# A change to a kernel

A Trainium2 kernel in raw Bass for eight cores. Each change is traced through the code before it is run; then its result is given, and at the end why.

## The inputs

From the reference program:

~~~python
kernel_name = 'mk_macaron_d1_jaxref_r8_61f9f3'
~~~

The reference program's inputs, by name, type and shape, before any split over the cores:

~~~text
L0_attn_hidden_states: float32 [16, 256, 256]
L0_attn_W_in: float32 [256, 1064]
L0_attn_conv_w: float32 [544, 4]
L0_attn_conv_b: float32 [544]
L0_attn_A_log: float32 [8]
L0_attn_D_skip: float32 [8]
L0_attn_dt_bias: float32 [8]
L0_attn_norm_w: float32 [512]
L0_attn_W_out: float32 [512, 256]
L0_ffn_Wg: float32 [2, 256]
L0_ffn_W0a: float32 [512, 256]
L0_ffn_b0a: float32 [512]
L0_ffn_W0b: float32 [256, 512]
L0_ffn_b0b: float32 [256]
L0_ffn_W1a: float32 [512, 256]
L0_ffn_b1a: float32 [512]
L0_ffn_W1b: float32 [256, 512]
L0_ffn_b1b: float32 [256]
~~~

## The kernel

This version passes the check below. Parts that the changes do not touch are left out, as marked.

~~~python
from contextlib import ExitStack
import numpy as np
import concourse.bass as bass
from concourse import mybir
F32 = mybir.dt.float32
BF16 = mybir.dt.bfloat16
F32R = mybir.dt.float32r
ALU = mybir.AluOpType
ACT = mybir.ActivationFunctionType
NCORES = 8
P = 128
BATCH, SEQ, D = 16, 256, 256
NSEQ = BATCH // NCORES
TOKENS = NSEQ * SEQ
TPS = SEQ // P
NTILE = NSEQ * TPS
KD = D // P
FF = 512
NEXP = 2
HT = NEXP * FF // P
NPAIR = HT // 2
DI = 512
NQ = DI // P
NH, HD = 8, 64
NS = 16
TAPS = 4
EPS = 1e-5
TC = TPS * NH
C_ROW, DT_ROW = 32, 64
BIAS_LO = 32
BC_ROWS = C_ROW + NS
W_BC, W_X, W_G, NWT = 0, 1, 1 + NQ, 1 + 2 * NQ
CONVS = 1 + NQ
Q_B0 = 0
Q_CW = Q_B0 + HT
Q_CB = Q_CW + CONVS * TAPS
Q_DS = Q_CB + CONVS
Q_NW = Q_DS + NQ
Q_DTB = Q_NW + NQ
Q_AL = Q_DTB + NH
Q_END = Q_AL + NH
K_ID = 0
K_TRI = K_ID + 4 * P
K_SUF = K_TRI + P
K_MASK = K_SUF + P
K_FIRST = K_MASK + P
K_END = K_FIRST + 1
A_LOW, A_HIGH = 60.0, 28.7
FAST = 200.0
SPLIT_BY_POOL = (6, 7)
MATRIX_BY_POOL = ((0, 0, 1), (0, 1, 0), (0, 1, 1), (1, 0, 1), (1, 1, 1))
NORMED_BY_ACT = (3,)
def artanh_series(n):
    nodes = (1 + np.cos(np.pi * (2 * np.arange(n) + 1) / (2 * n))) / 18
    r = np.sqrt(nodes)
    return [float(c) for c in np.linalg.solve(np.vander(nodes, n, increasing=True), 2 * np.arctanh(r) / r)]
NBANK = 8
PSUM_FILLS = [
# ... lines 59 to 61 left out
    [("T", 1), ("L2", 0, 1, 1), ("L2", 1, 0, 0), ("X", 0, 1), ("PX", 0, 1), ("O", 0, 0), ("CPT", 1), ("Y", 1, 0),
     ("L1", 2, 3), ("L2", 2, 1, 0)],
    [("L2", 0, 1, 0), ("L2", 1, 1, 0), ("L2", 1, 0, 1), ("DEC", 0, 1, 1), ("DT", 1), ("X", 1, 1), ("PX", 1, 1),
     ("L1", 2, 0), ("L1", 2, 2), ("O", 1, 1), ("L2", 2, 0, 1), ("L1", 3, 3), ("L2", 3, 1, 1)],
    [("L1", 1, 0), ("L2", 0, 0, 1), ("L1", 1, 2), ("X", 0, 0), ("BC", 1), ("G", 1, 0), ("DEC", 1, 1, 1), ("L1", 2, 1),
     ("Y", 1, 1), ("MS", 1, 0), ("MS", 1, 1), ("L2", 2, 0, 0), ("L1", 3, 2), ("L2", 3, 0, 0)],
    [("SB", 0), ("G", 0, 1), ("CPT", 0), ("Y", 0, 0), ("MS", 0, 0), ("MS", 0, 1)],
    [("SUM", 0), ("DEC", 0, 1, 0), ("DEC", 1, 0, 1), ("DEC", 1, 0, 0), ("T", 4), ("L1", 3, 0), ("L2", 3, 0, 1)],
    [("T", 3), ("DEC", 0, 0, 0), ("PX", 0, 0), ("HP", 0), ("Y", 0, 1), ("G", 1, 1), ("DEC", 1, 1, 0), ("T", 5),
     ("L1", 3, 1), ("L2", 3, 1, 0)],
]
def psum_places():
    return {what: (b, before) for b, fills in enumerate(PSUM_FILLS) for before, what in enumerate(fills)}
WI_PARTS = [slice(KD * P * m, KD * P * n) for m, n in ((W_BC, W_X), (W_X, W_X + 2), (W_X + 2, W_G), (W_G, W_G + 2),
                                                       (W_G + 2, NWT))]
def macaron(nc, x, wa, wb, win, wout, params, consts, wg, bout, out):
    ctx = ExitStack()
    with ctx:
        def sb(name, cols, dt=F32):
            return ctx.enter_context(nc.sbuf_tensor(name, [P, cols], dt))
        def sem(name):
            return ctx.enter_context(nc.semaphore(name))
        X = sb("X", NTILE * D)[:, :].rearrange("p (n d) -> p n d", d=D)
        n_wa, n_wb, n_wi, n_wo = NPAIR * KD * 2 * P, HT * D, NWT * KD * P, NQ * D
        WA = [sb(f"wa_{part}", n_wa, F32R) for part in ("hi", "lo")]
        WB = [sb(f"wb_{part}", n_wb, F32R) for part in ("hi", "lo")]
        WI = [sb(f"wi_{part}", n_wi, F32R) for part in ("hi", "lo")]
        wa2 = [w[:, :].rearrange("p (m k n) -> p m k n", m=NPAIR, k=KD) for w in WA]
        wb2 = [w[:, :].rearrange("p (k n) -> p k n", k=HT) for w in WB]
        wi2 = [w[:, :].rearrange("p (m k n) -> p m k n", m=NWT, k=KD) for w in WI]
        prm = sb("prm", Q_END)
        cst = sb("cst", K_END)
        ident, ident4 = cst[:, K_ID:K_ID + P], cst[:, K_ID:K_ID + 4 * P]
        bo, bias_row = sb("bo", NEXP * D), sb("bias_row", NEXP * D, F32R)
        ones_rows = sb("ones_rows", P, F32R)
        wgr = sb("wgr", NEXP * D)
        gprod = [wgr[:, D:2 * D], sb("gprod", D)[:, :]]
        ones = sb("ones", 1)
        stage_ab, stage_io = sb("stage_ab", n_wa + n_wb), sb("stage_io", n_wi + n_wo)
        st_wa, st_wb = stage_ab[:, 0:n_wa], stage_ab[:, n_wa:n_wa + n_wb]
        st_wi, st_wo = stage_io[:, 0:n_wi], stage_io[:, n_wi:n_wi + n_wo]
        def feature_major(place, at):
            return place[:, at:at + NQ * SEQ].rearrange("p (q n) -> p q n", q=NQ)
        n_f = NQ * SEQ
# ... lines 106 to 109 left out
        xt = [[sb(f"xt{s}_{part}", KD * SEQ, F32R)[:, :].rearrange("p (k n) -> p k n", k=KD) for part in ("hi", "lo")]
              for s in range(NSEQ)]
        NORMS = 3 * NSEQ
# ... lines 113 to 117 left out
        NFF = 2 * NSEQ
# ... lines 119 to 122 left out
        hid = [[sb(f"hid{s}_{part}", HT * SEQ, F32R)[:, :].rearrange("p (m n) -> p m n", m=HT) for part in ("hi", "lo")]
               for s in range(NSEQ)]
# ... lines 125 to 136 left out
        M = [sb(f"M{c}", NH * P) for c in range(TPS)]
# ... lines 138 to 143 left out
        bank = [ctx.enter_context(nc.psum_tensor(f"bank{n}", [P, 512], F32)) for n in range(NBANK)]
# ... lines 145 to 147 left out
        fills_done = [0] * NBANK
        def fill(pe, *what):
            b, before = place[what]
            assert fills_done[b] == before
            fills_done[b] += 1
            if before:
                pe.wait_ge(free[b], before)
            return bank[b], full[b]
        def filling(*what):
            b, _ = place[what]
            return bank[b], full[b]
        def filled(eng, *what):
            b, before = place[what]
            eng.wait_ge(full[b], before + 1)
            return bank[b], free[b]
        def emptied(eng, *what):
            b, before = place[what]
            eng.wait_ge(free[b], before + 1)
        s_x = [sem(f"x_in{n}") for n in range(NTILE)]
        s_wa = [sem(f"wa_in{p}") for p in range(NPAIR)]
        s_wb = [sem(f"wb_in{e}") for e in range(NEXP)]
        s_wi, s_wo, s_prm, s_id, s_cst, s_bo, s_wg, s_out = (sem(n) for n in (
            "wi_in", "wo_in", "params_in", "identity_in", "consts_in", "biases_in", "gate_in", "stored"))
        wa_split, wi_split = ([sem(f"{w}_{part}_done") for part in ("hi", "lo")] for w in ("wa", "wi"))
        wb_hi_done, wb_lo_done = sem("wb_hi_done"), [sem(f"wb_lo{e}_done") for e in range(NEXP)]
        ones_set, gate_set, wo_scaled = (sem(n) for n in ("ones_set", "gate_set", "wo_scaled"))
        bias_cleared, bias_hi_done, bias_set = (sem(n) for n in ("bias_cleared", "bias_hi_done", "bias_set"))
        ln = {e: sem(f"norm_{e}") for e in ("bn", "mv", "veps", "rstd", "shift0", "shift", "xn", "xn_act", "xhi")}
        ff = {e: sem(f"ffn_{e}") for e in ("dot", "masks", "hhi", "hlo", "hlo_pool")}
        dt = {e: sem(f"dt_{e}") for e in ("rows", "av", "clip0", "clip1", "eA", "e", "step", "dA")}
        mx = {e: sem(f"mix_{e}") for e in (
            "acc", "tap", "bc", "silu", "xd", "bwcp", "m", "m_pool", "yg", "sq", "ssq0", "ssq", "yr")}
        def product(pe, dst, lhs, rhs, ks, low_rhs=None, begin=True, end=True):
            passes = [(k, a, b) for k in ks for a, b in ((0, 0), (0, 1), (1, 0))]
            if low_rhs:
# ... lines 183 to 187 left out
                                stop=end and n == len(passes) - 1)
            return ins
        def pool_start(g):
            g.memset(warm, 1.0).then_inc(ones_set, 1)
            g.memset(ones[:, :], 1.0).then_inc(ones_set, 1)
            g.memset(mhalf[:, :], -0.5).then_inc(ones_set, 1)
            g.memset(cpt[:, :], 0.0).then_inc(ones_set, 1)
            g.memset(bo[:, :], 0.0).then_inc(bias_cleared, 1)
            g.memset(ones_rows[:, :].bitcast(F32), 1.0).then_inc(bias_cleared, 1)
        def pe_warm(pe, n):
            if n == 0:
                pe.wait_ge(ones_set, 1)
            pe.matmul(bank[NBANK - 1][:, 0:SEQ], warm[:, 0:P], warm, start=True, stop=True)
        def act_warm(a):
            a.wait_ge(ones_set, 2)
            a.activation(ssq[0][:, 0:1], ones[:, :], ACT.Gelu)
        def act_wa_hi(a, p):
            a.wait_ge(s_wa[p], 16)
            cols = slice(p * n_wa // NPAIR, (p + 1) * n_wa // NPAIR)
            a.activation(WA[0][:, cols], st_wa[:, cols], ACT.Copy).then_inc(wa_split[0], 1)
        def dve_wa_lo(v, p):
            v.wait_ge(wa_split[0], p + 1)
            cols = slice(p * n_wa // NPAIR, (p + 1) * n_wa // NPAIR)
            v.tensor_tensor(WA[1][:, cols], st_wa[:, cols], WA[0][:, cols].bitcast(F32),
                            ALU.subtract).then_inc(wa_split[1], 1)
        def act_wb_hi(a, n):
            a.wait_ge(s_wb[n // 2], 16)
            cols = slice(n * n_wb // 4, (n + 1) * n_wb // 4)
            a.activation(WB[0][:, cols], st_wb[:, cols], ACT.Copy).then_inc(wb_hi_done, 1)
        def wb_lo(eng, n):
            eng.wait_ge(wb_hi_done, n + 1)
            cols = slice(n * n_wb // 4, (n + 1) * n_wb // 4)
            eng.tensor_tensor(WB[1][:, cols], st_wb[:, cols], WB[0][:, cols].bitcast(F32),
                              ALU.subtract).then_inc(wb_lo_done[n // 2], 1)
        def act_wi_hi(a, n):
            a.wait_ge(s_wi, 16)
            cols = WI_PARTS[n]
            a.activation(WI[0][:, cols], st_wi[:, cols], ACT.Copy).then_inc(wi_split[0], 1)
        def pool_wi_lo(g, n):
            g.wait_ge(wi_split[0], n + 1)
            cols = WI_PARTS[n]
            g.tensor_tensor(WI[1][:, cols], st_wi[:, cols], WI[0][:, cols].bitcast(F32),
                            ALU.subtract).then_inc(wi_split[1], 1)
        def pool_wo_scale(g):
            g.wait_ge(s_prm, 16)
            g.wait_ge(s_wo, 16)
            w = st_wo.rearrange("p (q d) -> p q d", q=NQ)
            g.tensor_tensor(w, w, prm[:, Q_NW:Q_NW + NQ].unsqueeze(2).broadcast_to([P, NQ, D]), ALU.mult).then_inc(wo_scaled, 1)
        def pool_gate(g):
            g.wait_ge(s_wg, 16)
            g.tensor_tensor(wgr[:, 0:D], wgr[:, 0:D], wgr[:, D:2 * D], ALU.subtract).then_inc(gate_set, 1)
        def act_bias_hi(a):
            a.wait_ge(s_bo, 32)
            a.activation(bias_row[:, :], bo[:, :], ACT.Copy).then_inc(bias_hi_done, 1)
        def dve_bias_lo(v):
            v.wait_ge(bias_hi_done, 1)
            v.tensor_tensor(bias_row[BIAS_LO:BIAS_LO + 1, :], bo[BIAS_LO:BIAS_LO + 1, :],
                            bias_row[BIAS_LO:BIAS_LO + 1, :].bitcast(F32), ALU.subtract).then_inc(bias_set, 1)
        def dve_stats(v, n, t):
            layer, s = divmod(n, NSEQ)
            if layer == 0:
                v.wait_ge(s_x[s * TPS + t], 16)
            elif layer == 1:
                combined(v, s, t)
# ... lines 252 to 254 left out
        def dve_moments(v, n):
            v.wait_ge(ln["bn"], (n + 1) * TPS)
            for t in range(TPS):
                ins = v.bn_aggr(mv[:, n, t, :], st6[:, n, t, :])
            ins.then_inc(ln["mv"], 1)
        def dve_veps(v, n):
            v.wait_ge(ln["mv"], n + 1)
            v.tensor_scalar(veps[:, n, :], mv[:, n, :, 1], EPS, None, ALU.add).then_inc(ln["veps"], 1)
        def pool_rstd(g, n):
            if n == 0:
                g.wait_ge(ones_set, 3)
            g.wait_ge(ln["veps"], n + 1)
            g.tensor_tensor(rstd[:, n, :], veps[:, n, :], mhalf[:, :], ALU.pow).then_inc(ln["rstd"], 1)
        def pool_shift(g, n):
            g.wait_ge(ln["rstd"], n + 1)
            g.tensor_tensor(veps[:, n, :], mv[:, n, :, 0], rstd[:, n, :], ALU.mult).then_inc(ln["shift0"], 1)
            g.wait_ge(ln["shift0"], len([m for m in NORMED_BY_ACT if m <= n]))
            g.tensor_scalar(veps[:, n, :], veps[:, n, :], -1.0, None, ALU.mult).then_inc(ln["shift"], 1)
        def act_normed(a, n):
            s = n % NSEQ
            a.wait_ge(ln["shift"], len([m for m in NORMED_BY_ACT if m <= n]))
            for t in range(TPS):
                a.activation(xn[s][:, t, :], X[:, s * TPS + t, :], ACT.Identity, bias=veps[:, n, t:t + 1],
                             scale=rstd[:, n, t:t + 1]).then_inc(ln["xn_act"], 1)
        def normed_there(eng, n, t):
            by_act = len([m for m in NORMED_BY_ACT if m <= n])
            if n in NORMED_BY_ACT:
                eng.wait_ge(ln["xn_act"], (by_act - 1) * TPS + t + 1)
            else:
                eng.wait_ge(ln["xn"], (n - by_act) * TPS + t + 1)
        def dve_normed(v, n):
            s = n % NSEQ
            v.wait_ge(ln["rstd"], n + 1)
            for t in range(TPS):
                v.tensor_scalar(xn[s][:, t, :], X[:, s * TPS + t, :], mv[:, n, t, 0:1], rstd[:, n, t:t + 1],
                                ALU.subtract, ALU.mult).then_inc(ln["xn"], 1)
        def pe_turn(pe, n):
            s = n % NSEQ
            dst, done = fill(pe, "T", n)
            if n == 0:
                pe.wait_ge(s_id, 16)
            for t in range(TPS):
                normed_there(pe, n, t)
                for k in range(KD):
                    ins = pe.transpose(dst[:, k * SEQ + t * P:k * SEQ + (t + 1) * P], xn[s][:, t, k * P:(k + 1) * P],
                                       ident)
            ins.then_inc(done, 1)
        def act_xt_hi(a, n):
            src, _ = filled(a, "T", n)
            a.activation(xt[n % NSEQ][0].rearrange("p k n -> p (k n)"), src[:, :], ACT.Copy).then_inc(ln["xhi"], 1)
        def dve_xt_lo(v, n):
            v.wait_ge(ln["xhi"], n + 1)
            src, done = filled(v, "T", n)
            v.tensor_tensor(xt[n % NSEQ][1].rearrange("p k n -> p (k n)"), src[:, :],
                            xt[n % NSEQ][0].rearrange("p k n -> p (k n)").bitcast(F32),
                            ALU.subtract).then_inc(done, 1)
        def pe_by_xt(pe, n, dst, lhs):
            return product(pe, dst, lhs, lambda a, k: xt[n % NSEQ][a][:, k, :], range(KD),
                           low_rhs=lambda: emptied(pe, "T", n))
        def dve_gate(v, j):
            f, s = divmod(j, NSEQ)
            if j == 0:
                v.wait_ge(gate_set, 1)
            else:
                v.wait_ge(ff["dot"], j)
            normed_there(v, 2 * f * NSEQ + s, TPS - 1)
            for t in range(TPS):
                ins = v.scalar_tensor_tensor(out=gprod[t], in0=xn[s][:, t, :], scalar=1.0, in1=wgr[:, 0:D],
                                             op0=ALU.mult, op1=ALU.mult, accum_out=gdot[:, j, t:t + 1])
            ins.then_inc(ff["dot"], 1)
        def dve_masks(v, j):
            v.wait_ge(ff["dot"], j + 1)
            v.tensor_scalar(m0h[:, j, :], gdot[:, j, :], 0.0, 0.5, ALU.is_ge, ALU.mult)
            v.tensor_scalar(m1h[:, j, :], gdot[:, j, :], 0.0, 0.5, ALU.is_lt, ALU.mult).then_inc(ff["masks"], 1)
        def pe_first(pe, j, p):
            f, s = divmod(j, NSEQ)
            dst, done = fill(pe, "L1", j, p)
            norm = 2 * f * NSEQ + s
            pe.wait_ge(ln["xhi"], norm + 1)
            if j < NSEQ:
                pe.wait_ge(wa_split[1], p + 1)
            for m in range(2):
                ins = pe_by_xt(pe, norm, dst[:, m * SEQ:(m + 1) * SEQ], lambda a, k: wa2[a][:, p, k, m * P:(m + 1) * P])
            ins.then_inc(done, 1)
        def act_hidden(a, j, p):
            n = j * NPAIR + p
            src, done = filled(a, "L1", j, p)
            if j == 0:
                a.wait_ge(s_prm, 16)
            if n >= 2:
                hidden_split(a, n - 2)
            func = ACT.Gelu if p < NPAIR // NEXP else ACT.Relu
            for m in range(2):
                ins = a.activation(hidf[n % 2][:, m, :], src[:, m * SEQ:(m + 1) * SEQ], func,
                                   bias=prm[:, Q_B0 + 2 * p + m:Q_B0 + 2 * p + m + 1])
            ins.then_inc(done, 1)
        def act_hidden_hi(a, j, p):
            n = j * NPAIR + p
            emptied(a, "L1", j, p)
            a.activation(hid[j % NSEQ][0][:, 2 * p:2 * p + 2, :], hidf[n % 2], ACT.Copy).then_inc(ff["hhi"], 1)
        def hidden_lo(eng, j, p):
            n = j * NPAIR + p
            eng.wait_ge(ff["hhi"], n + 1)
            done = ff["hlo_pool"] if n in SPLIT_BY_POOL else ff["hlo"]
            eng.tensor_tensor(hid[j % NSEQ][1][:, 2 * p:2 * p + 2, :], hidf[n % 2],
                              hid[j % NSEQ][0][:, 2 * p:2 * p + 2, :].bitcast(F32), ALU.subtract).then_inc(done, 1)
        def hidden_split(eng, n):
            by_pool = len([m for m in SPLIT_BY_POOL if m <= n])
# ... lines 363 to 366 left out
        def pe_second(pe, j, t, p):
            s = j % NSEQ
            e, at = divmod(p, NPAIR // NEXP)
            if at == 0:
                dst, done = fill(pe, "L2", j, t, e)
                pe.wait_ge(bias_cleared, 2)
                pe.wait_ge(bias_set, 1)
                pe.matmul(dst[:, 0:D], ones_rows[:, :], bias_row[:, e * D:(e + 1) * D], start=True, stop=False)
            else:
                dst, done = filling("L2", j, t, e)
            if j < NSEQ:
                pe.wait_ge(wb_lo_done[e], 2)
            hidden_split(pe, j * NPAIR + p)
            ins = product(pe, dst[:, 0:D], lambda a, k: hid[s][a][:, k, t * P:(t + 1) * P],
                          lambda a, k: wb2[a][:, k, :], range(2 * p, 2 * p + 2), begin=False,
                          end=(at == NPAIR // NEXP - 1))
            if at == NPAIR // NEXP - 1:
                ins.then_inc(done, 1)
        def dve_half(v, j, t):
            v.wait_ge(ff["masks"], j + 1)
            if j < NSEQ:
                v.wait_ge(s_x[j * TPS + t], 16)
            else:
                emptied(v, "O", j - NSEQ, t)
            if j:
                combined(v, j - 1, t)
            src, done = filled(v, "L2", j, t, 0)
            v.scalar_tensor_tensor(out=part[:, t, :], in0=src[:, 0:D], scalar=m0h[:, j, t:t + 1],
                                   in1=X[:, (j % NSEQ) * TPS + t, :], op0=ALU.mult, op1=ALU.add).then_inc(done, 1)
        def dve_add(v, j, t):
            src, done = filled(v, "L2", j, t, 1)
            emptied(v, "L2", j, t, 0)
            v.scalar_tensor_tensor(out=X[:, (j % NSEQ) * TPS + t, :], in0=src[:, 0:D], scalar=m1h[:, j, t:t + 1],
                                   in1=part[:, t, :], op0=ALU.mult, op1=ALU.add).then_inc(done, 1)
        def combined(eng, j, t):
            emptied(eng, "L2", j, t, NEXP - 1)
        def pe_project(pe, s, dst, tile):
            pe.wait_ge(ln["xhi"], NSEQ + s + 1)
            return pe_by_xt(pe, NSEQ + s, dst, lambda a, k: wi2[a][:, tile, k, :])
        def pe_bcdt(pe, s):
            dst, done = fill(pe, "BC", s)
            pe.wait_ge(wi_split[1], 1)
            pe_project(pe, s, dst[:, 0:SEQ], W_BC).then_inc(done, 1)
        def pe_pair(pe, s, what, pair):
            dst, done = fill(pe, what, s, pair)
            first = (W_X if what == "X" else W_G) + 2 * pair
# ... lines 413 to 416 left out
        def conv_source(n, src):
            if n == 0:
                return slice(0, BC_ROWS), src[0:BC_ROWS, 0:SEQ]
            m = (n - 1) % 2
            return slice(0, P), src[:, m * SEQ:(m + 1) * SEQ]
        def conv_slot(s, n):
            return ("BC", s) if n == 0 else ("X", s, (n - 1) // 2)
# ... lines 424 to 449 left out
        def act_silu_x(a, s, pair):
            emptied(a, "X", s, pair)
            a.activation(xs[s][:, 2 * pair:2 * pair + 2, :], acc[s][:, 2 * pair + 1:2 * pair + 3, :],
                         ACT.Silu).then_inc(mx["silu"], 1)
        def act_gate(a, s, pair):
            src, done = filled(a, "G", s, pair)
            a.activation(gs[s][:, 2 * pair:2 * pair + 2, :].rearrange("p q n -> p (q n)"), src[:, :],
                         ACT.Silu).then_inc(done, 1)
        def pool_skip(g, s):
            g.wait_ge(mx["silu"], 2 * s + 2)
            g.tensor_tensor(xd[s][:, :, :], xs[s][:, :, :],
                            prm[:, Q_DS:Q_DS + NQ].unsqueeze(2).broadcast_to([P, NQ, SEQ]), ALU.mult).then_inc(mx["xd"], 1)
        def row(s):
            v, a, u, q = (dtv[s][:, n * TC:(n + 1) * TC] for n in range(4))
            dA, dtt, upto, after = (dec[s][:, k, :, :].rearrange("p c h -> p (c h)") for k in range(4))
            return v, a, u, q, dA, dtt, upto, after
        def by_head(ap):
            return ap.rearrange("p (n h) -> p n h", h=NH)
        def per_head(ap):
            return ap.unsqueeze(1).broadcast_to([P, TPS, NH])
        def act_dt_rows(a, s):
            src, _ = filled(a, "BC", s)
            a.activation(dt_rows[0:NH, :], src[DT_ROW:DT_ROW + NH, 0:SEQ], ACT.Copy).then_inc(dt["rows"], 1)
# ... lines 473 to 483 left out
        def dve_dt_abs(v, s):
            r, a = row(s)[0:2]
            emptied(v, "DT", s)
            v.scalar_tensor_tensor(out=a, in0=r, scalar=-1.0, in1=r, op0=ALU.mult, op1=ALU.max).then_inc(dt["av"], 1)
        def dve_clip(v):
            v.wait_ge(s_prm, 16)
            v.tensor_scalar(eA[:, 0:NH], prm[:, Q_AL:Q_AL + NH], A_LOW, None, ALU.min)
            v.tensor_scalar(eA[:, NH:2 * NH], prm[:, Q_AL:Q_AL + NH], A_LOW, 0.0, ALU.subtract,
                            ALU.max).then_inc(dt["clip0"], 1)
            v.wait_ge(dt["clip0"], 1)
            v.tensor_scalar(eA[:, NH:2 * NH], eA[:, NH:2 * NH], A_HIGH, None, ALU.min).then_inc(dt["clip1"], 1)
        def act_clip(a):
            a.wait_ge(dt["clip1"], 1)
            a.activation(eA[:, 2 * NH:4 * NH], eA[:, 0:2 * NH], ACT.Exp).then_inc(dt["eA"], 1)
        def act_e(a, s):
            _, av, _, _, _, _, e, _ = row(s)
            a.wait_ge(dt["av"], s + 1)
            a.activation(e, av, ACT.Exp, scale=-1.0).then_inc(dt["e"], 1)
        SERIES = artanh_series(5)
        DT_STEPS = 8 + len(SERIES)
# ... lines 504 to 535 left out
        def dt_done(eng, s):
            eng.wait_ge(dt["step"], (s + 1) * DT_STEPS)
        def act_dA(a, s):
            av, dA = row(s)[1], row(s)[4]
            dt_done(a, s)
            a.wait_ge(s_cst, 16)
            a.activation(dA, av, ACT.Exp, bias=cst[:, K_FIRST:K_FIRST + 1], scale=-1.0).then_inc(dt["dA"], 1)
        def pe_sums(pe, s):
            a = row(s)[1]
            dst, done = fill(pe, "SUM", s)
            pe.wait_ge(s_cst, 16)
            dt_done(pe, s)
            pe.matmul(dst[:, 0:TC], cst[:, K_TRI:K_TRI + P], a, start=True, stop=True)
            pe.matmul(dst[:, TC:2 * TC], cst[:, K_SUF:K_SUF + P], a, start=True, stop=True).then_inc(done, 1)
        def act_decays(a, s):
            src, done = filled(a, "SUM", s)
            a.activation(dec[s][:, 2:4, :, :].rearrange("p k c h -> p (k c h)"), src[:, 0:2 * TC], ACT.Exp,
                         scale=-1.0).then_inc(done, 1)
# ... lines 554 to 563 left out
        def act_bc(a, s):
            src, done = filled(a, "SB", s)
            a.activation(sbct[s][:, :], src[:, 0:SEQ + TPS * NS], ACT.Copy).then_inc(done, 1)
        def pe_decay(pe, s, c, half):
            dst, done = fill(pe, "DEC", s, c, half)
            pe.wait_ge(dt["dA"], s + 1)
            for h in range(4):
                ins = pe.transpose(dst[:, h * P:(h + 1) * P],
                                   dec[s][:, 0, c, 4 * half + h:4 * half + h + 1].broadcast_to([P, P]), ident)
            ins.then_inc(done, 1)
        def dve_scan(v, s, c, half):
            src, done = filled(v, "DEC", s, c, half)
            if s:
                matrix_there(v, s - 1, c, half)
            v.tensor_tensor_scan(decay[c][half][:, :], src[:, :], ident4, 0.0, ALU.mult, ALU.add).then_inc(done, 1)
        def matrix_there(eng, s, c, half):
            before = [(s2, c2, h) for s2 in range(NSEQ) for c2 in range(TPS) for h in range(2) if (s2, c2, h) <= (s, c, half)]
            by_pool = len([m for m in before if m in MATRIX_BY_POOL])
            if (s, c, half) in MATRIX_BY_POOL:
                eng.wait_ge(mx["m_pool"], by_pool)
            else:
                eng.wait_ge(mx["m"], len(before) - by_pool)
        def matrix(eng, s, c, half):
            emptied(eng, "SB", s)
            emptied(eng, "DEC", s, c, half)
            if s:
                filled(eng, "Y", s - 1, c)
            eng.tensor_tensor(M[c][:, half * 4 * P:(half + 1) * 4 * P].rearrange("p (h t) -> p h t", h=4),
                              decay[c][half][:, :].rearrange("p (h t) -> p h t", h=4),
                              sbct[s][:, c * P:(c + 1) * P].unsqueeze(1).broadcast_to([P, 4, P]),
                              ALU.mult).then_inc(mx["m_pool" if (s, c, half) in MATRIX_BY_POOL else "m"], 1)
        def pe_px(pe, s, c):
            dst, done = fill(pe, "PX", s, c)
# ... lines 597 to 600 left out
        def dve_xdt(v, s, c):
# ... lines 602 to 604 left out
            v.tensor_tensor(xdt[c][:, :].rearrange("p (h d) -> p h d", h=NH),
                            src[:, :].rearrange("p (h d) -> p h d", h=NH),
                            dec[s][:, 1, c, :].unsqueeze(2).broadcast_to([P, NH, HD]), ALU.mult).then_inc(done, 1)
        def pool_scaled_bc(g, s):
            emptied(g, "SB", s)
# ... lines 610 to 618 left out
        def by_pair(q):
            return slice(q * P // NQ, (q + 1) * P // NQ)
# ... lines 621 to 627 left out
        def dve_state(v, s):
            src, done = filled(v, "HP", s)
            if s:
                filled(v, "Y", s - 1, 1)
            v.tensor_tensor(hst[:, :], src[:, 0:P], cst[:, K_MASK:K_MASK + P], ALU.mult).then_inc(done, 1)
        def pe_cpt(pe, s):
            dst, done = fill(pe, "CPT", s)
            pe.wait_ge(mx["bwcp"], s + 1)
            pe.transpose(dst[:, 0:P], cp[:, :], ident).then_inc(done, 1)
        def act_cpt(a, s):
            src, done = filled(a, "CPT", s)
            if s:
                filled(a, "Y", s - 1, 1)
            if s == 0:
                a.wait_ge(ones_set, 4)
            for q in range(NQ):
                ins = a.activation(cpt[by_pair(q), q * P:(q + 1) * P], src[by_pair(q), 0:P], ACT.Copy)
            ins.then_inc(done, 1)
        def pe_y(pe, s, c):
            dst, done = fill(pe, "Y", s, c)
            emptied(pe, "PX", s, c)
# ... lines 649 to 686 left out
        def pe_ms(pe, s, c):
            dst, done = fill(pe, "MS", s, c)
            pe.wait_ge(ones_set, 3)
            pe.wait_ge(mx["ssq"], s * TPS + c + 1)
            pe.matmul(dst[:, 0:1], ssq[c][:, :], ones[:, :], start=True, stop=True).then_inc(done, 1)
        def pe_out(pe, s, c):
            dst, done = fill(pe, "O", s, c)
            pe.wait_ge(wo_scaled, 1)
            pe.wait_ge(mx["yg"], s * TPS + c + 1)
            for q in range(NQ):
# ... lines 697 to 699 left out
        def dve_mean_square(v, s, c):
            n = s * TPS + c
            src, done = filled(v, "MS", s, c)
            v.tensor_scalar(yv[:, n:n + 1], src[:, 0:1], 1.0 / DI, EPS, ALU.mult, ALU.add).then_inc(done, 1)
        def pool_rms(g, s, c):
            n = s * TPS + c
            emptied(g, "MS", s, c)
            g.tensor_tensor(yr[:, n:n + 1], yv[:, n:n + 1], mhalf[:, 0:1], ALU.pow).then_inc(mx["yr"], 1)
        def dve_final(v, s, c):
            n = s * TPS + c
            src, done = filled(v, "O", s, c)
            v.wait_ge(mx["yr"], n + 1)
            v.scalar_tensor_tensor(out=X[:, n, :], in0=src[:, 0:D], scalar=yr[:, n:n + 1], in1=X[:, n, :],
                                   op0=ALU.mult, op1=ALU.add).then_inc(done, 1)
        block = ctx.enter_context(nc.Block())
        @block.sync
        def _(sp):
            xv = x.rearrange("(n p) d -> n p d", p=P)
            ov = out.rearrange("(n p) d -> n p d", p=P)
            pair = n_wa // NPAIR
            for t in range(TPS):
                sp.dma_start(X[:, t, :], xv[t]).then_inc(s_x[t], 16)
            sp.dma_start(st_wa[:, 0:pair], wa[:, 0:pair]).then_inc(s_wa[0], 16)
            sp.dma_start(cst[:, 0:P], consts[:, 0:P]).then_inc(s_id, 16)
            sp.dma_start(st_wa[:, pair:2 * pair], wa[:, pair:2 * pair]).then_inc(s_wa[1], 16)
            sp.dma_start(prm[:, :], params).then_inc(s_prm, 16)
            for n in range(TPS, NTILE):
                sp.dma_start(X[:, n, :], xv[n]).then_inc(s_x[n], 16)
            for p in range(2, NPAIR):
                sp.dma_start(st_wa[:, p * pair:(p + 1) * pair], wa[:, p * pair:(p + 1) * pair]).then_inc(s_wa[p], 16)
            sp.dma_start(wgr[:, :], wg).then_inc(s_wg, 16)
            sp.wait_ge(bias_cleared, 1)
            for at in (0, BIAS_LO):
                sp.dma_start(bo[at:at + 1, :], bout).then_inc(s_bo, 16)
            for e in range(NEXP):
                half = slice(e * n_wb // NEXP, (e + 1) * n_wb // NEXP)
                sp.dma_start(st_wb[:, half], wb[:, half]).then_inc(s_wb[e], 16)
            sp.dma_start(st_wi, win).then_inc(s_wi, 16)
            sp.dma_start(cst[:, P:K_END], consts[:, P:K_END]).then_inc(s_cst, 16)
            sp.dma_start(st_wo, wout).then_inc(s_wo, 16)
            for n in range(NTILE):
                combined(sp, NSEQ + n // TPS, n % TPS)
                sp.dma_start(ov[n], X[:, n, :]).then_inc(s_out, 16)
            sp.wait_ge(s_out, 16 * NTILE)
        @block.tensor
        def _(pe):
            for n in range(19):
                pe_warm(pe, n)
            pe_turn(pe, 0)
            for n in range(19, 23):
                pe_warm(pe, n)
            pe_first(pe, 0, 0)
            pe_first(pe, 0, 1)
            pe_first(pe, 0, 3)
            pe_turn(pe, 1)
            pe_first(pe, 0, 2)
            pe_second(pe, 0, 1, 0)
            pe_first(pe, 1, 0)
            pe_second(pe, 0, 1, 1)
            pe_second(pe, 0, 0, 0)
            pe_second(pe, 0, 0, 1)
# ... lines 761 to 846 left out
        def _(a):
            act_warm(a)
            act_wa_hi(a, 0)
            act_wa_hi(a, 1)
            act_xt_hi(a, 0)
            act_wa_hi(a, 2)
            act_wa_hi(a, 3)
            act_hidden(a, 0, 0)
            act_hidden_hi(a, 0, 0)
            act_bias_hi(a)
            act_wb_hi(a, 0)
            act_hidden(a, 0, 1)
            act_wb_hi(a, 1)
            act_hidden_hi(a, 0, 1)
            act_xt_hi(a, 1)
            act_wb_hi(a, 2)
            act_hidden(a, 0, 2)
            act_wi_hi(a, 0)
            act_wb_hi(a, 3)
            act_hidden_hi(a, 0, 2)
            act_wi_hi(a, 1)
            act_hidden(a, 0, 3)
            act_wi_hi(a, 2)
            act_hidden_hi(a, 0, 3)
# ... lines 871 to 939 left out
        def _(v):
# ... lines 941 to 948 left out
            dve_wa_lo(v, 1)
            dve_wa_lo(v, 2)
            dve_stats(v, 1, 1)
            dve_wa_lo(v, 3)
            dve_moments(v, 1)
            dve_veps(v, 1)
            dve_gate(v, 0)
            dve_masks(v, 0)
            dve_normed(v, 1)
            wb_lo(v, 0)
            hidden_lo(v, 0, 0)
            dve_bias_lo(v)
            wb_lo(v, 1)
            hidden_lo(v, 0, 1)
            dve_xt_lo(v, 1)
            hidden_lo(v, 0, 2)
            dve_clip(v)
            hidden_lo(v, 0, 3)
            dve_gate(v, 1)
            dve_half(v, 0, 1)
            dve_half(v, 0, 0)
            hidden_lo(v, 1, 0)
            dve_add(v, 0, 0)
            dve_add(v, 0, 1)
            dve_stats(v, 2, 0)
# ... lines 974 to 1112 left out
            dve_add(v, 3, 0)
            dve_add(v, 3, 1)
        @block.gpsimd
        def _(g):
            pool_start(g)
            pool_rstd(g, 0)
            pool_gate(g)
            pool_rstd(g, 1)
            wb_lo(g, 2)
            wb_lo(g, 3)
            pool_wo_scale(g)
            pool_wi_lo(g, 0)
            pool_wi_lo(g, 1)
            pool_rstd(g, 2)
            hidden_lo(g, 1, 2)
            hidden_lo(g, 1, 3)
            pool_wi_lo(g, 2)
            pool_wi_lo(g, 3)
            pool_rstd(g, 3)
            pool_shift(g, 3)
            pool_wi_lo(g, 4)
            pool_scaled_bc(g, 0)
            matrix(g, 0, 0, 1)
            matrix(g, 0, 1, 0)
            pool_skip(g, 0)
            matrix(g, 0, 1, 1)
            pool_squares(g, 0, 0)
            pool_squares(g, 0, 1)
            pool_rms(g, 0, 0)
            pool_rms(g, 0, 1)
            pool_scaled_bc(g, 1)
            matrix(g, 1, 0, 1)
            pool_rstd(g, 4)
            pool_skip(g, 1)
            matrix(g, 1, 1, 1)
            pool_squares(g, 1, 0)
            pool_squares(g, 1, 1)
            pool_rms(g, 1, 0)
            pool_rms(g, 1, 1)
            pool_rstd(g, 5)
def kernel(**inputs):
# ... lines 1154 to 1157 left out
    def tiles(w, k):
        return w.reshape(k, P, -1).transpose(1, 0, 2)
    def flat(w):
        return np.ascontiguousarray(w.reshape(P, -1))
    def rows(v):
        return np.broadcast_to(v.reshape(1, -1), (P, v.size))
    def by_column_tile(w, width):
        return tiles(w, KD).reshape(P, KD, -1, width).transpose(0, 2, 1, 3)
    wa = flat(by_column_tile(np.concatenate([a["ffn_W0a"], a["ffn_W1a"]]).T, 2 * P))
    wb = flat(tiles(np.concatenate([a["ffn_W0b"].T, a["ffn_W1b"].T]), HT))
    w = a["attn_W_in"]
    first = np.zeros((D, P), f)
    first[:, 0:NS] = w[:, 2 * DI:2 * DI + NS]
    first[:, C_ROW:C_ROW + NS] = w[:, 2 * DI + NS:2 * DI + 2 * NS]
    first[:, DT_ROW:DT_ROW + NH] = w[:, 2 * DI + 2 * NS:]
    win = flat(by_column_tile(np.concatenate([first, w[:, DI:2 * DI], w[:, 0:DI]], axis=1), P))
    wout = flat(tiles(a["attn_W_out"], NQ))
    prm = np.zeros((P, Q_END), f)
    prm[:, Q_B0:Q_B0 + HT] = np.concatenate([a["ffn_b0a"], a["ffn_b1a"]]).reshape(HT, P).T
    cw, cb = a["attn_conv_w"], a["attn_conv_b"]
    for n in range(CONVS):
        for at, lo, hi in ([(0, DI, DI + NS), (C_ROW, DI + NS, DI + 2 * NS)] if n == 0 else
                           [(0, (n - 1) * P, n * P)]):
            prm[at:at + hi - lo, Q_CW + n * TAPS:Q_CW + (n + 1) * TAPS] = cw[lo:hi]
            prm[at:at + hi - lo, Q_CB + n] = cb[lo:hi]
    prm[:, Q_DS:Q_DS + NQ] = np.repeat(a["attn_D_skip"], HD).reshape(NQ, P).T
    prm[:, Q_NW:Q_NW + NQ] = a["attn_norm_w"].reshape(NQ, P).T
    prm[:, Q_DTB:Q_DTB + NH] = rows(a["attn_dt_bias"])
    prm[:, Q_AL:Q_AL + NH] = rows(a["attn_A_log"])
    bout = np.concatenate([a["ffn_b0b"], a["ffn_b1b"]]).reshape(1, -1)
    wg = np.ascontiguousarray(rows(a["ffn_Wg"]))
    cst = np.zeros((P, K_END), f)
    cst[:, K_ID:K_ID + 4 * P] = np.tile(np.eye(P, dtype=f), (1, 4))
    cst[:, K_TRI:K_TRI + P] = np.triu(np.ones((P, P), f))
    cst[:, K_SUF:K_SUF + P] = np.tril(np.ones((P, P), f), -1)
    cst[:, K_MASK:K_MASK + P] = np.tile(np.kron(np.eye(NH // NQ, dtype=f), np.ones((NS, HD), f)), (NQ, 1))
    cst[0, K_FIRST] = -FAST
    x = a["attn_hidden_states"].reshape(NCORES, TOKENS, D)
    shared = {"wa": wa, "wb": wb, "win": win, "wout": wout, "prm": prm, "cst": cst, "wg": wg, "bout": bout}
    nc = bacc.Bacc("TRN2", target_bir_lowering=False, num_devices=NCORES)
    args = [nc.dram_tensor("in_x", (TOKENS, D), F32, kind="ExternalInput").ap()]
    args += [nc.dram_tensor(f"in_{n}", v.shape, F32, kind="ExternalInput").ap() for n, v in shared.items()]
    out = nc.dram_tensor("out_0", (TOKENS, D), F32, kind="ExternalOutput").ap()
    macaron(nc, *args, out)
    each = [dict({f"in_{n}": v for n, v in shared.items()}, in_x=np.ascontiguousarray(x[c])) for c in range(NCORES)]
    r = run_bass_kernel_spmd(nc, each, core_ids=list(range(NCORES)))
    return np.concatenate([r.results[c]["out_0"] for c in range(NCORES)]).reshape(BATCH, SEQ, D)
~~~

## The check

Each version is built for the chip and then run in the instruction-level simulator with its race detector on. The run must end, and the outputs must be finite and agree with the reference within bounds. A version can fail by a data race, a semaphore race, a deadlock, NaN or inf, wrong values, a read of memory that it has not written, or a refusal by the build. The simulator fills memory that was never written with NaN and refuses most reads of bytes that still belong to an earlier tile.

## Change 1, to the kernel above

~~~diff
--- before.py
+++ after.py
@@ -40,7 +40,7 @@
 Q_AL = Q_DTB + NH
 Q_END = Q_AL + NH
 K_ID = 0
-K_TRI = K_ID + 4 * P
+K_TRI = K_ID + P
 K_SUF = K_TRI + P
 K_MASK = K_SUF + P
 K_FIRST = K_MASK + P
@@ -65,16 +65,17 @@
      ("L1", 2, 0), ("L1", 2, 2), ("O", 1, 1), ("L2", 2, 0, 1), ("L1", 3, 3), ("L2", 3, 1, 1)],
     [("L1", 1, 0), ("L2", 0, 0, 1), ("L1", 1, 2), ("X", 0, 0), ("BC", 1), ("G", 1, 0), ("DEC", 1, 1, 1), ("L1", 2, 1),
      ("Y", 1, 1), ("MS", 1, 0), ("MS", 1, 1), ("L2", 2, 0, 0), ("L1", 3, 2), ("L2", 3, 0, 0)],
-    [("SB", 0), ("G", 0, 1), ("CPT", 0), ("Y", 0, 0), ("MS", 0, 0), ("MS", 0, 1)],
+    [("WG",), ("SB", 0), ("G", 0, 1), ("CPT", 0), ("Y", 0, 0), ("MS", 0, 0), ("MS", 0, 1)],
     [("SUM", 0), ("DEC", 0, 1, 0), ("DEC", 1, 0, 1), ("DEC", 1, 0, 0), ("T", 4), ("L1", 3, 0), ("L2", 3, 0, 1)],
     [("T", 3), ("DEC", 0, 0, 0), ("PX", 0, 0), ("HP", 0), ("Y", 0, 1), ("G", 1, 1), ("DEC", 1, 1, 0), ("T", 5),
      ("L1", 3, 1), ("L2", 3, 1, 0)],
 ]
 def psum_places():
     return {what: (b, before) for b, fills in enumerate(PSUM_FILLS) for before, what in enumerate(fills)}
+WI_LOADS = (2, 3, 4)
 WI_PARTS = [slice(KD * P * m, KD * P * n) for m, n in ((W_BC, W_X), (W_X, W_X + 2), (W_X + 2, W_G), (W_G, W_G + 2),
                                                        (W_G + 2, NWT))]
-def macaron(nc, x, wa, wb, win, wout, params, consts, wg, bout, out):
+def macaron(nc, x, ident_in, wa, params, wg, bout, wb, win, consts, wout, out):
     ctx = ExitStack()
     with ctx:
         def sb(name, cols, dt=F32):
@@ -91,12 +92,12 @@
         wi2 = [w[:, :].rearrange("p (m k n) -> p m k n", m=NWT, k=KD) for w in WI]
         prm = sb("prm", Q_END)
         cst = sb("cst", K_END)
-        ident, ident4 = cst[:, K_ID:K_ID + P], cst[:, K_ID:K_ID + 4 * P]
+        ident, ident4 = cst[:, K_ID:K_ID + P], sb("ident4", 4 * P)[:, :]
         bo, bias_row = sb("bo", NEXP * D), sb("bias_row", NEXP * D, F32R)
         ones_rows = sb("ones_rows", P, F32R)
-        wgr = sb("wgr", NEXP * D)
-        gprod = [wgr[:, D:2 * D], sb("gprod", D)[:, :]]
-        ones = sb("ones", 1)
+        wg_row, wgr = sb("gprod", NEXP * D), sb("wgr", D)
+        gprod = [wg_row[:, t * D:(t + 1) * D] for t in range(TPS)]
+        ones, ones_row = sb("ones", 1), sb("ones_row", P)
         stage_ab, stage_io = sb("stage_ab", n_wa + n_wb), sb("stage_io", n_wi + n_wo)
         st_wa, st_wb = stage_ab[:, 0:n_wa], stage_ab[:, n_wa:n_wa + n_wb]
         st_wi, st_wo = stage_io[:, 0:n_wi], stage_io[:, n_wi:n_wi + n_wo]
@@ -166,11 +167,13 @@
         s_x = [sem(f"x_in{n}") for n in range(NTILE)]
         s_wa = [sem(f"wa_in{p}") for p in range(NPAIR)]
         s_wb = [sem(f"wb_in{e}") for e in range(NEXP)]
-        s_wi, s_wo, s_prm, s_id, s_cst, s_bo, s_wg, s_out = (sem(n) for n in (
-            "wi_in", "wo_in", "params_in", "identity_in", "consts_in", "biases_in", "gate_in", "stored"))
+        s_wi = [sem(f"wi_in{n}") for n in range(len(WI_LOADS))]
+        s_wo, s_prm, s_id, s_cst, s_bo, s_wg, s_out = (sem(n) for n in (
+            "wo_in", "params_in", "identity_in", "consts_in", "biases_in", "gate_in", "stored"))
         wa_split, wi_split = ([sem(f"{w}_{part}_done") for part in ("hi", "lo")] for w in ("wa", "wi"))
         wb_hi_done, wb_lo_done = sem("wb_hi_done"), [sem(f"wb_lo{e}_done") for e in range(NEXP)]
-        ones_set, gate_set, wo_scaled = (sem(n) for n in ("ones_set", "gate_set", "wo_scaled"))
+        ones_set, gate_row_set, ident4_set, wo_scaled = (sem(n) for n in (
+            "ones_set", "gate_row_set", "ident4_set", "wo_scaled"))
         bias_cleared, bias_hi_done, bias_set = (sem(n) for n in ("bias_cleared", "bias_hi_done", "bias_set"))
         ln = {e: sem(f"norm_{e}") for e in ("bn", "mv", "veps", "rstd", "shift0", "shift", "xn", "xn_act", "xhi")}
         ff = {e: sem(f"ffn_{e}") for e in ("dot", "masks", "hhi", "hlo", "hlo_pool")}
@@ -191,8 +194,9 @@
             g.memset(warm, 1.0).then_inc(ones_set, 1)
             g.memset(ones[:, :], 1.0).then_inc(ones_set, 1)
             g.memset(mhalf[:, :], -0.5).then_inc(ones_set, 1)
+            g.memset(bo[:, :], 0.0).then_inc(bias_cleared, 1)
+            g.memset(ones_row[0:1, :], 1.0).then_inc(ones_set, 1)
             g.memset(cpt[:, :], 0.0).then_inc(ones_set, 1)
-            g.memset(bo[:, :], 0.0).then_inc(bias_cleared, 1)
             g.memset(ones_rows[:, :].bitcast(F32), 1.0).then_inc(bias_cleared, 1)
         def pe_warm(pe, n):
             if n == 0:
@@ -219,8 +223,10 @@
             cols = slice(n * n_wb // 4, (n + 1) * n_wb // 4)
             eng.tensor_tensor(WB[1][:, cols], st_wb[:, cols], WB[0][:, cols].bitcast(F32),
                               ALU.subtract).then_inc(wb_lo_done[n // 2], 1)
+        def wi_load(n):
+            return next(k for k, last in enumerate(WI_LOADS) if n <= last)
         def act_wi_hi(a, n):
-            a.wait_ge(s_wi, 16)
+            a.wait_ge(s_wi[wi_load(n)], 16)
             cols = WI_PARTS[n]
             a.activation(WI[0][:, cols], st_wi[:, cols], ACT.Copy).then_inc(wi_split[0], 1)
         def pool_wi_lo(g, n):
@@ -233,9 +239,21 @@
             g.wait_ge(s_wo, 16)
             w = st_wo.rearrange("p (q d) -> p q d", q=NQ)
             g.tensor_tensor(w, w, prm[:, Q_NW:Q_NW + NQ].unsqueeze(2).broadcast_to([P, NQ, D]), ALU.mult).then_inc(wo_scaled, 1)
-        def pool_gate(g):
-            g.wait_ge(s_wg, 16)
-            g.tensor_tensor(wgr[:, 0:D], wgr[:, 0:D], wgr[:, D:2 * D], ALU.subtract).then_inc(gate_set, 1)
+        def dve_gate_row(v):
+            v.wait_ge(s_wg, 16)
+            v.tensor_tensor(wg_row[0:1, 0:D], wg_row[0:1, 0:D], wg_row[0:1, D:2 * D], ALU.subtract).then_inc(gate_row_set, 1)
+        def pe_gate_rows(pe):
+            dst, done = fill(pe, "WG")
+            pe.wait_ge(ones_set, 4)
+            pe.wait_ge(gate_row_set, 1)
+            pe.matmul(dst[:, 0:D], ones_row[0:1, :], wg_row[0:1, 0:D], start=True, stop=True).then_inc(done, 1)
+        def act_gate_rows(a):
+            src, done = filled(a, "WG")
+            a.activation(wgr[:, :], src[:, 0:D], ACT.Copy).then_inc(done, 1)
+        def act_ident4(a):
+            a.wait_ge(s_id, 16)
+            a.activation(ident4.rearrange("p (h n) -> p h n", h=4), ident.unsqueeze(1).broadcast_to([P, 4, P]),
+                         ACT.Copy).then_inc(ident4_set, 1)
         def act_bias_hi(a):
             a.wait_ge(s_bo, 32)
             a.activation(bias_row[:, :], bo[:, :], ACT.Copy).then_inc(bias_hi_done, 1)
@@ -314,7 +332,7 @@
         def dve_gate(v, j):
             f, s = divmod(j, NSEQ)
             if j == 0:
-                v.wait_ge(gate_set, 1)
+                emptied(v, "WG")
             else:
                 v.wait_ge(ff["dot"], j)
             normed_there(v, 2 * f * NSEQ + s, TPS - 1)
@@ -573,6 +591,7 @@
             ins.then_inc(done, 1)
         def dve_scan(v, s, c, half):
             src, done = filled(v, "DEC", s, c, half)
+            v.wait_ge(ident4_set, 1)
             if s:
                 matrix_there(v, s - 1, c, half)
             v.tensor_tensor_scan(decay[c][half][:, :], src[:, :], ident4, 0.0, ALU.mult, ALU.add).then_inc(done, 1)
@@ -639,7 +658,7 @@
             if s:
                 filled(a, "Y", s - 1, 1)
             if s == 0:
-                a.wait_ge(ones_set, 4)
+                a.wait_ge(ones_set, 5)
             for q in range(NQ):
                 ins = a.activation(cpt[by_pair(q), q * P:(q + 1) * P], src[by_pair(q), 0:P], ACT.Copy)
             ins.then_inc(done, 1)
@@ -712,45 +731,75 @@
             v.scalar_tensor_tensor(out=X[:, n, :], in0=src[:, 0:D], scalar=yr[:, n:n + 1], in1=X[:, n, :],
                                    op0=ALU.mult, op1=ALU.add).then_inc(done, 1)
         block = ctx.enter_context(nc.Block())
-        @block.sync
-        def _(sp):
-            xv = x.rearrange("(n p) d -> n p d", p=P)
-            ov = out.rearrange("(n p) d -> n p d", p=P)
-            pair = n_wa // NPAIR
-            for t in range(TPS):
-                sp.dma_start(X[:, t, :], xv[t]).then_inc(s_x[t], 16)
-            sp.dma_start(st_wa[:, 0:pair], wa[:, 0:pair]).then_inc(s_wa[0], 16)
-            sp.dma_start(cst[:, 0:P], consts[:, 0:P]).then_inc(s_id, 16)
-            sp.dma_start(st_wa[:, pair:2 * pair], wa[:, pair:2 * pair]).then_inc(s_wa[1], 16)
+        xv = x.rearrange("(n p) d -> n p d", p=P)
+        ov = out.rearrange("(n p) d -> n p d", p=P)
+        def sp_x(sp, n):
+            sp.dma_start(X[:, n, :], xv[n]).then_inc(s_x[n], 16)
+        def sp_identity(sp):
+            sp.dma_start(cst[:, 0:P], ident_in).then_inc(s_id, 16)
+        def sp_params(sp):
             sp.dma_start(prm[:, :], params).then_inc(s_prm, 16)
-            for n in range(TPS, NTILE):
-                sp.dma_start(X[:, n, :], xv[n]).then_inc(s_x[n], 16)
-            for p in range(2, NPAIR):
-                sp.dma_start(st_wa[:, p * pair:(p + 1) * pair], wa[:, p * pair:(p + 1) * pair]).then_inc(s_wa[p], 16)
-            sp.dma_start(wgr[:, :], wg).then_inc(s_wg, 16)
+        def sp_wa(sp, p):
+            cols = slice(p * n_wa // NPAIR, (p + 1) * n_wa // NPAIR)
+            sp.dma_start(st_wa[:, cols], wa[p]).then_inc(s_wa[p], 16)
+        def sp_gate(sp):
+            sp.dma_start(wg_row[0:1, :], wg).then_inc(s_wg, 16)
+        def sp_bias(sp):
             sp.wait_ge(bias_cleared, 1)
             for at in (0, BIAS_LO):
                 sp.dma_start(bo[at:at + 1, :], bout).then_inc(s_bo, 16)
-            for e in range(NEXP):
-                half = slice(e * n_wb // NEXP, (e + 1) * n_wb // NEXP)
-                sp.dma_start(st_wb[:, half], wb[:, half]).then_inc(s_wb[e], 16)
-            sp.dma_start(st_wi, win).then_inc(s_wi, 16)
-            sp.dma_start(cst[:, P:K_END], consts[:, P:K_END]).then_inc(s_cst, 16)
+        def sp_wb(sp, e):
+            cols = slice(e * n_wb // NEXP, (e + 1) * n_wb // NEXP)
+            sp.dma_start(st_wb[:, cols], wb[e]).then_inc(s_wb[e], 16)
+        def sp_wi(sp, n):
+            first = WI_PARTS[WI_LOADS[n - 1] + 1].start if n else 0
+            sp.dma_start(st_wi[:, first:WI_PARTS[WI_LOADS[n]].stop], win[n]).then_inc(s_wi[n], 16)
+        def sp_consts(sp):
+            sp.dma_start(cst[:, P:K_END], consts).then_inc(s_cst, 16)
+        def sp_wo(sp):
             sp.dma_start(st_wo, wout).then_inc(s_wo, 16)
-            for n in range(NTILE):
-                combined(sp, NSEQ + n // TPS, n % TPS)
-                sp.dma_start(ov[n], X[:, n, :]).then_inc(s_out, 16)
+        def sp_store(sp, n):
+            combined(sp, NSEQ + n // TPS, n % TPS)
+            sp.dma_start(ov[n], X[:, n, :]).then_inc(s_out, 16)
+        def sp_stored(sp):
             sp.wait_ge(s_out, 16 * NTILE)
+        @block.sync
+        def _(sp):
+            sp_x(sp, 0)
+            sp_x(sp, 1)
+            sp_identity(sp)
+            sp_wa(sp, 0)
+            sp_params(sp)
+            sp_wa(sp, 1)
+            sp_x(sp, 2)
+            sp_x(sp, 3)
+            sp_wa(sp, 2)
+            sp_wa(sp, 3)
+            sp_gate(sp)
+            sp_bias(sp)
+            sp_wb(sp, 0)
+            sp_wb(sp, 1)
+            sp_wi(sp, 0)
+            sp_consts(sp)
+            sp_wi(sp, 1)
+            sp_wi(sp, 2)
+            sp_wo(sp)
+            sp_store(sp, 0)
+            sp_store(sp, 1)
+            sp_store(sp, 2)
+            sp_store(sp, 3)
+            sp_stored(sp)
         @block.tensor
         def _(pe):
-            for n in range(19):
+            for n in range(34):
                 pe_warm(pe, n)
             pe_turn(pe, 0)
-            for n in range(19, 23):
+            for n in range(34, 40):
                 pe_warm(pe, n)
             pe_first(pe, 0, 0)
             pe_first(pe, 0, 1)
             pe_first(pe, 0, 3)
+            pe_gate_rows(pe)
             pe_turn(pe, 1)
             pe_first(pe, 0, 2)
             pe_second(pe, 0, 1, 0)
@@ -851,6 +900,8 @@
             act_xt_hi(a, 0)
             act_wa_hi(a, 2)
             act_wa_hi(a, 3)
+            act_ident4(a)
+            act_gate_rows(a)
             act_hidden(a, 0, 0)
             act_hidden_hi(a, 0, 0)
             act_bias_hi(a)
@@ -952,8 +1003,7 @@
             dve_wa_lo(v, 3)
             dve_moments(v, 1)
             dve_veps(v, 1)
-            dve_gate(v, 0)
-            dve_masks(v, 0)
+            dve_gate_row(v)
             dve_normed(v, 1)
             wb_lo(v, 0)
             hidden_lo(v, 0, 0)
@@ -964,6 +1014,8 @@
             hidden_lo(v, 0, 2)
             dve_clip(v)
             hidden_lo(v, 0, 3)
+            dve_gate(v, 0)
+            dve_masks(v, 0)
             dve_gate(v, 1)
             dve_half(v, 0, 1)
             dve_half(v, 0, 0)
@@ -1116,7 +1168,6 @@
         def _(g):
             pool_start(g)
             pool_rstd(g, 0)
-            pool_gate(g)
             pool_rstd(g, 1)
             wb_lo(g, 2)
             wb_lo(g, 3)
@@ -1163,14 +1214,19 @@
         return np.broadcast_to(v.reshape(1, -1), (P, v.size))
     def by_column_tile(w, width):
         return tiles(w, KD).reshape(P, KD, -1, width).transpose(0, 2, 1, 3)
+    def blocks(w, ends):
+        return [np.ascontiguousarray(w[:, lo:hi]) for lo, hi in zip([0] + ends[:-1], ends)]
     wa = flat(by_column_tile(np.concatenate([a["ffn_W0a"], a["ffn_W1a"]]).T, 2 * P))
+    wa = blocks(wa, [(p + 1) * wa.shape[1] // NPAIR for p in range(NPAIR)])
     wb = flat(tiles(np.concatenate([a["ffn_W0b"].T, a["ffn_W1b"].T]), HT))
+    wb = blocks(wb, [(e + 1) * wb.shape[1] // NEXP for e in range(NEXP)])
     w = a["attn_W_in"]
     first = np.zeros((D, P), f)
     first[:, 0:NS] = w[:, 2 * DI:2 * DI + NS]
     first[:, C_ROW:C_ROW + NS] = w[:, 2 * DI + NS:2 * DI + 2 * NS]
     first[:, DT_ROW:DT_ROW + NH] = w[:, 2 * DI + 2 * NS:]
-    win = flat(by_column_tile(np.concatenate([first, w[:, DI:2 * DI], w[:, 0:DI]], axis=1), P))
+    win = blocks(flat(by_column_tile(np.concatenate([first, w[:, DI:2 * DI], w[:, 0:DI]], axis=1), P)),
+                 [WI_PARTS[n].stop for n in WI_LOADS])
     wout = flat(tiles(a["attn_W_out"], NQ))
     prm = np.zeros((P, Q_END), f)
     prm[:, Q_B0:Q_B0 + HT] = np.concatenate([a["ffn_b0a"], a["ffn_b1a"]]).reshape(HT, P).T
@@ -1185,20 +1241,25 @@
     prm[:, Q_DTB:Q_DTB + NH] = rows(a["attn_dt_bias"])
     prm[:, Q_AL:Q_AL + NH] = rows(a["attn_A_log"])
     bout = np.concatenate([a["ffn_b0b"], a["ffn_b1b"]]).reshape(1, -1)
-    wg = np.ascontiguousarray(rows(a["ffn_Wg"]))
+    wg = a["ffn_Wg"].reshape(1, -1)
     cst = np.zeros((P, K_END), f)
-    cst[:, K_ID:K_ID + 4 * P] = np.tile(np.eye(P, dtype=f), (1, 4))
+    cst[:, K_ID:K_ID + P] = np.eye(P, dtype=f)
     cst[:, K_TRI:K_TRI + P] = np.triu(np.ones((P, P), f))
     cst[:, K_SUF:K_SUF + P] = np.tril(np.ones((P, P), f), -1)
     cst[:, K_MASK:K_MASK + P] = np.tile(np.kron(np.eye(NH // NQ, dtype=f), np.ones((NS, HD), f)), (NQ, 1))
     cst[0, K_FIRST] = -FAST
     x = a["attn_hidden_states"].reshape(NCORES, TOKENS, D)
-    shared = {"wa": wa, "wb": wb, "win": win, "wout": wout, "prm": prm, "cst": cst, "wg": wg, "bout": bout}
+    ident, cst = blocks(cst, [P, K_END])
+    groups = {"ident": [ident], "wa": wa, "prm": [prm], "wg": [wg], "bout": [bout], "wb": wb, "win": win, "cst": [cst],
+              "wout": [wout]}
+    shared = {f"in_{g}{n}": v for g, vs in groups.items() for n, v in enumerate(vs)}
     nc = bacc.Bacc("TRN2", target_bir_lowering=False, num_devices=NCORES)
     args = [nc.dram_tensor("in_x", (TOKENS, D), F32, kind="ExternalInput").ap()]
-    args += [nc.dram_tensor(f"in_{n}", v.shape, F32, kind="ExternalInput").ap() for n, v in shared.items()]
+    for g, vs in groups.items():
+        there = [nc.dram_tensor(f"in_{g}{n}", v.shape, F32, kind="ExternalInput").ap() for n, v in enumerate(vs)]
+        args.append(there if g in ("wa", "wb", "win") else there[0])
     out = nc.dram_tensor("out_0", (TOKENS, D), F32, kind="ExternalOutput").ap()
     macaron(nc, *args, out)
-    each = [dict({f"in_{n}": v for n, v in shared.items()}, in_x=np.ascontiguousarray(x[c])) for c in range(NCORES)]
+    each = [dict(shared, in_x=np.ascontiguousarray(x[c])) for c in range(NCORES)]
     r = run_bass_kernel_spmd(nc, each, core_ids=list(range(NCORES)))
     return np.concatenate([r.results[c]["out_0"] for c in range(NCORES)]).reshape(BATCH, SEQ, D)
~~~

### Trace

1. The diff in order.
   - `K_TRI` moves to `K_ID + P`, so `K_END` = 513.
   - `("WG",)` becomes the first fill of the list that begins with `("SB", 0)`.
   - `WI_LOADS` is added, and the arguments of `macaron` are reordered.
   - `ident4` becomes its own SBUF tensor. `wg_row` is [P,512] and named `gprod`, `wgr` shrinks to [P,256], and `ones_row` is new.
   - `s_wi` becomes three semaphores. `gate_set` gives way to `gate_row_set` and `ident4_set`.
   - `pool_start` gains a memset and moves the one of `bo`.
   - `pool_gate` is replaced by `dve_gate_row`, `pe_gate_rows` and `act_gate_rows`. `act_ident4` is new.
   - `dve_gate`, `dve_scan` and `act_cpt` change waits.
   - The sync queue is rewritten as helpers.
   - PE runs 34+6 warm matmuls and gets `pe_gate_rows` after `pe_first(pe, 0, 3)`.
   - ACT gets `act_ident4` and `act_gate_rows` before `act_hidden(a, 0, 0)`.
   - DVE gets `dve_gate_row` early, and `dve_gate(v, 0)` moves later.
   - The host packing is split into blocks.

2. Constants. TRI starts at 128, SUF at 256, MASK at 384, FIRST at 512, END at 513. The host cuts `cst` at 128 and 513, so `consts` has 385 columns, and `cst[:, P:K_END]` is 385 wide. `ident_in` has 128. These agree.

3. Weight loads. `WI_PARTS` stops are 256, 768, 1280, 1792, 2304. The host blocks are 0:1280, 1280:1792, 1792:2304. `sp_wi` gives first = 0, then `WI_PARTS[3].start` = 1280, then `WI_PARTS[4].start` = 1792. `wi_load` maps 0,1,2 to 0, 3 to 1 and 4 to 2. Each ACT read therefore waits for the DMA that wrote its columns. `wa[p]` and `wb[e]` are cut by the same fractions as `cols`.

4. Does the argument order match? `groups` runs ident, wa, prm, wg, bout, wb, win, cst, wout, after x. The signature has `ident_in, wa, params, wg, bout, wb, win, consts, wout, out`. It matches, with lists for wa, wb and win.

5. Pool start. The `ones_set` increments are warm 1, ones 2, mhalf 3, ones_row 4, cpt 5. `pe_gate_rows` waits for 4 and `act_cpt` for 5. `bias_cleared` still has `bo` first, so the sync wait of 1 covers it. All increments come from one engine whose queue is FIFO.

6. Gate row data. The DMA writes `wg_row[0:1, :]`, and DVE waits `s_wg` 16 and subtracts in place, with both inputs starting at partition 0. PE waits `gate_row_set` 1 and forms a K=1 product, 128 by 256, in fp32, inside one bank. ACT copies it to `wgr`. `dve_gate(v, 0)` waits `emptied(v, "WG")`, so its writes over `gprod[t]` come after the PE read and its read of `wgr` after the ACT write. Data order is sound where these instructions run.

7. `ident4`. ACT waits `s_id` and writes [P,4,P] from a broadcast source. `dve_scan` waits `ident4_set` 1. The write precedes the read.

8. Which bank is WG in? Three source lines are left out before the printed lists. There are `NBANK = 8` banks, and six lists are printed. A ninth list would index past `bank`, so the left-out lines hold at most two lists. The printed ones are then banks 2 to 7 and WG is the first fill of bank 5. `SB 0` now has before = 1 and waits for the `free` increment that `act_gate_rows` makes. The warm matmuls use bank 7, whose first fill `("T", 3)` follows them on PE.

9. Can PE reach `pe_gate_rows`? Its order is T 0, L1 (0,0), L1 (0,1), L1 (0,3), then WG. Where do these L1 fills live? The printed lists contain L1 entries with j = 1, 2 or 3 only: (2,3); (2,0), (2,2), (3,3); (1,0), (1,2), (2,1), (3,2); (3,0); (3,1). No L1 with j = 0 is among them, and no T 0. `place[what]` must find each one, so all three L1 fills are in the at most two left-out lists, and the diff does not touch those lists.

10. Three fills in at most two banks means two share one. `fill` asserts the order within a list and, where before > 0, does `pe.wait_ge(free[b], before)`. Every earlier fill of that list must therefore have been emptied. Try the arrangement [T 0, L1 (0,1), ...] and [L1 (0,0), L1 (0,3), ...]: L1 (0,3) waits for `free` = 1, from emptying L1 (0,0). Try [T 0, L1 (0,0), L1 (0,3)] and [L1 (0,1)]: L1 (0,3) waits for `free` = 2, which again includes L1 (0,0). If (0,0) and (0,1) share a bank, (0,1) waits. If (0,1) and (0,3) share one, (0,3) waits for `act_hidden(a, 0, 1)`. In every arrangement PE, at or before `pe_first(pe, 0, 3)`, needs an `act_hidden` of p = 0 or 1.

11. Who empties an L1? Only `act_hidden`, by `ins.then_inc(done, 1)` with `done` = `free[b]` from `filled`. T 0 is emptied by `dve_xt_lo`, which cannot supply the missing count because `before` counts all earlier fills.

12. What does ACT wait for now? The order is `act_wa_hi(a, 3)`, `act_ident4(a)`, `act_gate_rows(a)`, `act_hidden(a, 0, 0)`. `act_gate_rows` does `filled(a, "WG")`, that is `full[5] >= 1`. Bank 5's first `full` increment is on the matmul in `pe_gate_rows`, since the next fill there, `SB 0`, itself waits for `free[5]` 1. The Trainium skill's page on PSUM states that the ScalarE queue is strict FIFO, so `act_hidden(a, 0, 0)` cannot pass the blocked copy.

13. On PE, the skill's TensorE page lets only LDWEIGHTS be pulled ahead, while MATMULs stay in program order. The sequencer wait inside `fill` stands before `pe_gate_rows`. The cycle is: PE's L1 fill waits for `act_hidden`, which is behind `act_gate_rows`, which waits for `pe_gate_rows`, which is behind that L1 fill. Before the change ACT had no such wait there, and `act_hidden(a, 0, 0)` needed only the first L1 fill and params.

14. Could another engine break the cycle? DVE reaches `dve_gate_row` after work fed by ACT's `act_wa_hi` and by the loads, and supplies only `gate_row_set`. Pool and sync increment neither `full[5]` nor the L1 banks' `free`. Nothing does.

15. Left-out bodies (`pe_pair`, `product`, `pe_bc` and others) do not enter this cycle. The places it rests on are fixed by counting. The loads, constants and data order close. The PE–ACT cycle is certain on every schedule and comes early, so the forecast is a run that stops with PE at an L1 fill and ACT at `act_gate_rows`.

Verdict before the run: it deadlocks (chance of passing: 4 in 100).

### Result

The version deadlocked.

~~~text
DeadlockException: Deadlock detected!
simulate(): machine quiescent with 13 timeline(s) still parked — deadlock:
  Core 0: PE waits for ACT, ACT waits for PE.
  Core 0: PE is stuck at I-167 (EventSemaphore, just before kernel.py:190): free1 (Sem109) is 0 and must be >= 1. ACT I-1137 (Activation, kernel.py:366) would add 1, but comes 3 instructions after I-1133, where ACT is stuck; 13 more instructions would add to it.
  Core 0: ACT is stuck at I-1133 (Activation, kernel.py:252): full5 (Sem105) is 0 and must be >= 1. PE I-184 (Matmult, kernel.py:249) would add 1, but comes 14 instructions after I-167, where PE is stuck; 6 more instructions would add to it.
  Core 0: DVE is stuck at I-1394 (TensorTensor, kernel.py:224): wb_hi_done (
~~~

## Trying a fix

Step 13 found this cycle. PE's I-167 waits on free1 in the L1 fill before `pe_gate_rows`; ACT's I-1137 is `act_hidden(a, 0, 0)`, queued behind I-1133, `act_gate_rows`, whose full5 comes from I-184. The copy must follow the hidden activations that release PE.

~~~diff
--- before.py
+++ after.py
@@ -902,5 +902,4 @@
             act_wa_hi(a, 3)
             act_ident4(a)
-            act_gate_rows(a)
             act_hidden(a, 0, 0)
             act_hidden_hi(a, 0, 0)
@@ -908,4 +907,5 @@
             act_wb_hi(a, 0)
             act_hidden(a, 0, 1)
+            act_gate_rows(a)
             act_wb_hi(a, 1)
             act_hidden_hi(a, 0, 1)
~~~

Both first hidden activations now precede the copy, so `pe_first(pe, 0, 3)` gets its free count and PE reaches `pe_gate_rows`. `dve_gate_row` stands before every `hidden_lo`, and the consumer `dve_gate(v, 0)` comes after `hidden_lo(v, 0, 3)`, so no new cycle shows. No count or space changes. The risk is a second fault in the rewritten loads or in left-out lines that the early stop hid. Chance of passing: 90 in 100.

The patched version passed the check.

The run confirms that moving `act_gate_rows(a)` behind the first two hidden activations cures the cycle, and that no second fault stood behind it; the patched version was not run on a chip. It gives up nothing of the change, only the copy's early place. Moving `pe_gate_rows(pe)` ahead of `pe_first(pe, 0, 3)` would break the same cycle, though that was not tried.

## Why change 1 failed

The deciding rule is in the code: each queue meets its waits in order. The Trainium skill's page on PSUM says that the ScalarE queue is strict FIFO, and its TensorE page keeps MATMULs in program order. Before the change Pool formed the gate difference in `pool_gate`, so ACT's queue held no wait on a PE product there. A chip would hang too (not run).

The trace in hindsight. Steps 9 to 13 decided it, and the message agrees with them.

Step 14 has one false phrase: DVE "supplies only `gate_row_set`". It also increments `wa_split[1]` and `ln["xn"]`, which PE needs. Neither is the missing count, and DVE was parked at `wb_hi_done`, already past `dve_gate_row`.

Steps 8 to 10 rested on the left-out lines, by counting and not by guess. The deadlock left the loads, constants and data order of steps 2 to 7 unsettled; the pass of the patched version supports them.

To carry over. When a new PE-to-ACT handoff is inserted into existing queues, compare its place in both: list which ACT drains PE needs before it reaches the producing matmul, and check that the new ACT wait stands behind all of them, counting bank reuse.
